# A change to a kernel

A Trainium2 kernel in raw Bass. Each change is traced through the code before it is run; then its result is given, and at the end why.

## The inputs

The reference program's inputs, by name, type and shape:

~~~text
x: float32 [16, 128, 256]
ctx_2048: float32 [16, 128, 256]
L0_attn_norm1_w: float32 [256]
L0_attn_left_W: float32 [256, 256]
L0_attn_left_b: float32 [256]
L0_attn_right_W: float32 [256, 256]
L0_attn_right_b: float32 [256]
L0_attn_conv_w: float32 [4, 256]
L0_attn_conv_b: float32 [256]
L0_attn_ga_W: float32 [256, 256]
L0_attn_ga_b: float32 [256]
L0_attn_gx_W: float32 [256, 256]
L0_attn_gx_b: float32 [256]
L0_attn_a_param: float32 [256]
L0_attn_out_W: float32 [256, 256]
L0_attn_out_b: float32 [256]
L0_attn_norm2_w: float32 [256]
L0_attn_up1_W: float32 [256, 768]
L0_attn_up1_b: float32 [768]
L0_attn_up2_W: float32 [256, 768]
L0_attn_up2_b: float32 [768]
L0_attn_down_W: float32 [768, 256]
L0_attn_down_b: float32 [256]
L0_xattn_ssm_kernel: float32 [16, 256]
L0_xattn_D: float32 [16]
L0_ffn_gate_w: float32 [64, 256]
L0_ffn_w_gate: float32 [64, 256, 176]
L0_ffn_w_up: float32 [64, 256, 176]
L0_ffn_w_down: float32 [64, 176, 256]
L0_ffn_sh_gate: float32 [352, 256]
L0_ffn_sh_up: float32 [352, 256]
L0_ffn_sh_down: float32 [256, 352]
~~~

## The kernel

This version passes the check below. Parts that the changes do not touch are left out, as marked.

~~~python
from contextlib import ExitStack
import concourse.bass as bass
from concourse import mybir
F32 = mybir.dt.float32
I32 = mybir.dt.int32
ALU = mybir.AluOpType
ACT = mybir.ActivationFunctionType
AX = mybir.AxisListType
P = 128
B, S, D = 16, 128, 256
T = B * S
C = D // P
G = 4
NB = B // G
TG = NB * S
F = 768
FJ = F // P
HD = 8
HEADS = S // HD
CH = 2 * HEADS
CH_DVE = 22
PAIRS = HD * (HD + 1) // 2
PW = PAIRS * NB
E, FE, CAP, TOPK = 64, 176, 64, 6
FH = FE // 2
FS = 352
FSC = [128, 128, 96]
EP = E // 2
FA = 64
FB = FH - FA
RING = 8
DRING = 6
WRING = 17
W_X2, W_CONV = 8, 3
ROW = D + 2 * E
NY = T * TOPK
HALF = TOPK * D // 2
NBLK = T // P
KW = P - 1 + D
DVE_SUMS = (3, 7, 11, 15)
POOL_SUMS = (2, 9)
PE_SUMS = tuple(b for b in range(NBLK) if b not in DVE_SUMS + POOL_SUMS)
EPS_RMS, EPS_LN, LRU_C = 1e-8, 1e-5, 8.0
COLS = {}
# ... lines 45 to 47 left out
NCOLS = sum(n for _, n in COLS.values())
DOFF = [sum(HD - k for k in range(d)) for d in range(HD)]
class Steps:
    def __init__(self, sem, per):
        self.sem, self.per = sem, per
    def begin(self, g):
        self.base, self.n = self.per * g, 0
    def did(self, ins):
        ins.then_inc(self.sem, 1)
        self.n += 1
        return self.base + self.n
    def end(self):
        assert self.n == self.per, (self.n, self.per)
class Shared:
    pass
def build(nc, x, ctx_in, cols_in, outb_in, downb_in, d_in, kpad_in, wlr_in, wg_in, wo_in, wup_in, wdn_in,
# ... lines 64 to 69 left out
    v.rows_dram = nc.dram_tensor("rows_dram", (T + P, ROW), F32, kind="Internal").ap()
    v.taps_dram = nc.dram_tensor("taps_dram", (HEADS, KW), F32, kind="Internal").ap()
    v.y_dram = nc.dram_tensor("y_dram", (NY, D), F32, kind="Internal").ap()
    v.u_dram = nc.dram_tensor("u_dram", (T, D), F32, kind="Internal").ap()
    with ExitStack() as stack:
        def sb(name, shape, dt=F32):
            return stack.enter_context(nc.sbuf_tensor(name, shape, dt))
        def sem(name):
            return stack.enter_context(nc.semaphore(name))
# ... lines 79 to 81 left out
        v.ident = sb("ident", [P, P])
        v.zeros = sb("zeros", [P, HALF])
# ... lines 84 to 93 left out
        v.x3T = sb("x3T", [P, C, TG])
        v.votes = sb("votes", [P, NB, E])
        v.cand = sb("cand", [E, CAP + TG])
        v.sgl = sb("sgl", [P, 2, TG])
# ... lines 98 to 103 left out
        v.prob = sb("prob", [P, EP])
# ... lines 105 to 107 left out
        at = [0]
        def take(n, region=None):
            v = (arena if region is None else region)[:, at[0]:at[0] + n]
            at[0] += n
            return v
# ... lines 113 to 140 left out
        at[0] = at_left
        v.tmp = take(2 * CH * HD * NB).rearrange("p (t g n) -> p t g n", t=2, g=CH)
        def expert_weights(n, region):
            ring = []
            for _ in range(n):
                gu = take(2 * C * 2 * FE, region).rearrange("p (e c n) -> p e c n", e=2, c=C)
                ring.append((gu, take(3 * D, region).rearrange("p (k n) -> p k n", k=3)))
            return ring
        at[0] = 0
        v.ring = expert_weights(2, wextra)
        at[0] = 0
        v.ring += expert_weights(W_X2, arena)
        assert at[0] <= at_x2
        v.ring += expert_weights(W_CONV, arena)
        assert at[0] <= at_conv
        v.ring += expert_weights(WRING - 2 - W_X2 - W_CONV, arena)
        v.u = sb("u", [P, NB, D])
        v.xg = [take(ROW) for _ in range(2)]
        for t in (v.x2, v.u):
            v.xg += [t[:].rearrange("p b n -> p (b n)")[:, k * ROW:(k + 1) * ROW] for k in range(2)]
        xgx = sb("xgx", [P, RING - 6, ROW])
        v.xg += [xgx[:, k, :] for k in range(RING - 6)]
        at[0] = 0
        sgl, x3T = v.sgl[:].rearrange("p k n -> p (k n)"), v.x3T[:].rearrange("p c n -> p (c n)")
        v.he = take(2 * (2 * FA + 4 * FB), sgl).rearrange("p (k n) -> p k n", k=2)
        v.sge = take(2 * FE, sgl).rearrange("p (k n) -> p k n", k=2)
        at[0] = 0
        v.heT = take(2 * 2 * P, x3T).rearrange("p (k f n) -> p k f n", k=2, f=2)
        v.xgT = take(2 * C * P, x3T).rearrange("p (k c n) -> p k c n", k=2, c=C)
        v.dout = v.shh[:].rearrange("p f n -> p (f n)").rearrange("p (r n) -> p r n", r=DRING)
        at[0] = 0
        yin = take(NBLK * TOPK * D).rearrange("p (k n) -> p k n", k=NBLK)
        v.yin = [yin[:, k, :] for k in range(NBLK)]
        v.ysum = take(len(DVE_SUMS + POOL_SUMS) * D).rearrange("p (k n) -> p k n", k=len(DVE_SUMS + POOL_SUMS))
        at[0] = (WRING - 4) * (2 * C * 2 * FE + 3 * D)
        v.yu = v.fin = take(NBLK * D).rearrange("p (k n) -> p k n", k=NBLK)
        v.us = sb("us", [P, NB, D])
# ... lines 178 to 190 left out
        v.ss1, v.rms1, v.inv1 = st[:, 0], st[:, 1], st[:, 2]
        v.ss2, v.rms2, v.inv2 = st[:, 3], st[:, 4], st[:, 5]
        v.sdA, v.isA, v.sdB, v.isB, v.mx, v.sm = (st[:, k] for k in range(6, 12))
        v.tb = [stack.enter_context(nc.psum_tensor(f"tb{k}", [P, 512], F32)) for k in range(2)]
        v.mb = [stack.enter_context(nc.psum_tensor(f"mb{k}", [P, 512], F32)) for k in range(4)]
        v.kb = [stack.enter_context(nc.psum_tensor(f"kb{k}", [P, 512], F32)) for k in range(2)]
        names = """consts_in x_in ctx_in_s idn flip_s turned toep_s tables lru_s tnum_s shw_in zero_out
            w_lr w_gates w_out w_up w_down taps_in taps_s taps_out kv_ready conv_done conv_evac
            ss1_s rms1_s inv1_s xn_s x_tr xT_s lr_done left_s right_s cvs gates_done gate_s act_a th_s dve_h
            mult_s lr_s out_done xo_s xs_s x1_s ss2_s rms2_s x1n_s x1_tr x1T_s up_done gelu_s h_s down_done y_s
            lnA_s sdA_s x2_s x2_tr q_s qstep qpool o_tr u_s lnB_s sdB_s x3_s x3_tr x3T_s logit_done logit_read exp_s
            dve_r rows_s rows_out vote_tr voteT_s pick_s pickT_s idx_s shu_done shg_s shh_s shd_done sh_s sums_out
            prob_s rank_s yi_s u_in pool_f sum_pool g_tr gT_s gu_done sg_s he_s ht_done heT_s dn_done dout_s sum_pe sum_dve stats_s aggr_s fsd f_s out_s isA_s isB_s isF_s shF_s mx_s consts_s ybase_s""".split()
        for n, count in (("load", WRING), ("gat", RING), ("scat", DRING)):
            names += [f"{n}{k}" for k in range(count)]
        v.s = {n: sem(n) for n in names}
# ... lines 207 to 212 left out
def col(v, name, k, p=P):
    o, n = COLS[name]
    assert k < n
    return v.cols[0:p, o + k:o + k + 1]
def conv_bank(v, h, head):
    if head and h >= 12:
        return (v.tb[0], v.tb[1], v.kb[1], v.mb[0])[h - 12]
    return v.mb[h % 4]
def wait(e, sem, value):
    if not (isinstance(value, int) and value <= 0):
        e.wait_ge(sem, value)
def wait_apart(e, v, sem, value):
    if not isinstance(value, int):
        value = e.to_reg(value)
        e.wait_ge(v.s["consts_s"], 1)
    e.wait_ge(sem, value)
def over_groups(e, step):
    step(0, None, None)
    step(1, 0, None)
    for g in range(2, G):
        step(g, g - 1, g - 2)
    step(None, G - 1, G - 2)
def sync_program(nc, block, v):
    s = v.s
    @block.sync
    def _(e):
        def load_x(g):
            if not (isinstance(g, int) and g == 0):
                wait_apart(e, v, s["xn_s"], 4 * g)
                wait(e, s["xo_s"], g)
                wait(e, s["xs_s"], 2 * g)
            e.dma_start(v.xin, v.x[bass.ds(g * NB, NB), :, :].rearrange("b s d -> s b d")).then_inc(s["x_in"], 16)
        def load_ctx(g):
            if not (isinstance(g, int) and g == 0):
                wait_apart(e, v, s["kv_ready"], 4 * g)
            e.dma_start(v.ctxT[:], v.ctx_in[bass.ds(g, 1)].rearrange("o p c n -> (o p) c n")).then_inc(s["ctx_in_s"], 16)
# ... lines 249 to 270 left out
        for k in range(8):
            for h in range(2):
                e.dma_start(yv[:, 2 * k:2 * k + 2, h * HALF:(h + 1) * HALF], v.zeros[:, None, :].to_broadcast((P, 2, HALF)))\
                    .then_inc(s["zero_out"], 16)
        load_ctx(1)
        for g in range(2, G):
            load_x(g)
            load_ctx(g)
        def load_pair(p, place, name):
            e.dma_start(place[0], v.wgu_in[p:p + 1].rearrange("o p e c n -> (o p) e c n")).then_inc(s[name], 16)
            for f in range(2):
                e.dma_start(place[1][f * FA:(f + 1) * FA, 0:2, :], v.wd_in[p:p + 1, 0:FA, :, f, :].rearrange("o r e n -> (o r) e n"))\
                    .then_inc(s[name], 16)
            e.dma_start(place[1][0:4 * FB, 2, :], v.wd_in[p:p + 1, FA:FH].rearrange("o r e f n -> (o r e f) n")).then_inc(s[name], 16)
        for p in range(2):
            load_pair(p, v.ring[p], f"load{p}")
        e.wait_ge(s["x2_s"], 4 * G)
        for p in range(2, 2 + W_X2):
            load_pair(p, v.ring[p], f"load{p}")
        e.wait_ge(s["conv_done"], HEADS * G)
        for p in range(2 + W_X2, 2 + W_X2 + W_CONV):
            load_pair(p, v.ring[p], f"load{p}")
        e.wait_ge(s["o_tr"], 2 * G)
        for p in range(2 + W_X2 + W_CONV, WRING):
            load_pair(p, v.ring[p], f"load{p}")
        for p in range(WRING, EP):
            e.wait_ge(s["dn_done"], p - WRING + 1)
            load_pair(p, v.ring[p % WRING], f"load{p % WRING}")
        e.wait_ge(s["sums_out"], 16 * G)
        e.wait_ge(s["dn_done"], WRING)
        e.dma_start(v.yu, v.u_dram.rearrange("(b s) d -> s b d", s=P)).then_inc(s["u_in"], 16)
        for r in range(DRING):
            e.wait_ge(s[f"scat{r}"], 16 * len(range(r, EP, DRING)))
        for b in range(NBLK):
            e.dma_start(v.yin[b], v.y_dram[b * P * TOPK:(b + 1) * P * TOPK, :].rearrange("(s k) d -> s (k d)", k=TOPK)).then_inc(s[f"load{b}"], 16)
        for b in range(NBLK):
            e.wait_ge(s["f_s"], b + 1)
            e.dma_start(v.out[b], v.fin[:, b, :]).then_inc(s["out_s"], 16)
        e.wait_ge(s["out_s"], 16 * NBLK)
HDVE = 12
RDVE = 8
QSTEPS = 2 * HD - 1
QPART = 3
PDVE = 17
LAG = 4
def pool_program(nc, block, v):
    s = v.s
    psteps = Steps(s["qpool"], QSTEPS)
    @block.gpsimd
    def _(e):
        e.memset(v.zeros[:], 0.0).then_inc(s["idn"], 1)
        e.memset(v.ident[:], 0.0).then_inc(s["idn"], 1)
        e.wait_ge(s["idn"], 2)
        e.affine_select(out=v.ident[:], in_=v.ident[:], compare_op=ALU.not_equal, fill=1.0, base=0,
                        pattern=[[-1, P]], channel_multiplier=1).then_inc(s["idn"], 1)
        e.memset(v.flip[:], 0.0).then_inc(s["flip_s"], 1)
# ... lines 327 to 330 left out
        e.iota(v.trash[:], pattern=[[1, 1]], base=T, channel_multiplier=1,
               allow_small_or_imprecise_dtypes=True).then_inc(s["tnum_s"], 1)
        e.dma_start(v.rows_dram[T:T + P, :], v.zeros[:, 0:ROW]).then_inc(s["rows_out"], 16)
        e.wait_ge(s["consts_in"], 16 * 3)
        def products(gt, hb):
            wait(e, s["ctx_in_s"], 16 * gt + 16)
            wait(e, s["conv_done"], HEADS * gt + 4 * (hb - 1))
            cx = v.ctxT[:].rearrange("p c (h n) -> p c h n", h=HEADS)[:, :, 4 * hb:4 * hb + 4, :]
            for d in range(HD):
                n = (HD - d) * NB
                last = e.tensor_tensor(v.kv[:, hb % 2, :, :, DOFF[d] * NB:DOFF[d] * NB + n],
                                       cx[:, :, :, 0:n], cx[:, :, :, d * NB:d * NB + n], ALU.mult)
            last.then_inc(s["kv_ready"], 1)
# ... lines 344 to 376 left out
        def rows_out(g):
            wait(e, s["rows_s"], g + 1)
            e.dma_start(v.rows_dram[bass.ds(g * TG, TG), :].rearrange("(b s) n -> s b n", s=S), v.rows[:])\
                .then_inc(s["rows_out"], 16)
        def store_sums(g):
            wait(e, s["sh_s"], 2 * g + 2)
            e.dma_start(v.u_dram.rearrange("(b s) d -> s b d", s=S)[:, bass.ds(g * NB, NB), :], v.us[:]).then_inc(s["sums_out"], 16)
        over_groups(e, step)
        def gather(p):
            r = p % RING
            if p >= RING:
                e.wait_ge(s["g_tr"], p - RING + 1)
                e.wait_ge(s["yi_s"], p - RING + 1)
                e.wait_ge(s["prob_s"], p - RING + 1)
            e.indirect_dma_start(out=v.xg[r], out_offset=None, in_=v.rows_dram[:, :],
                                 in_offset=bass.IndirectOffsetOnAxis(ap=v.idx_all[:, p:p + 1], axis=0))\
                .then_inc(s[f"gat{r}"], 16)
        def scatter(p):
            r = p % DRING
            e.wait_ge(s["dout_s"], p + 1)
            e.wait_ge(s["yi_s"], p + 1)
            e.indirect_dma_start(out=v.y_dram[:, :], out_offset=bass.IndirectOffsetOnAxis(ap=v.y_all[:, p:p + 1], axis=0),
                                 in_=v.dout[:, r, :], in_offset=None, bounds_check=NY - 1, oob_is_err=False)\
                .then_inc(s[f"scat{r}"], 16)
# ... lines 401 to 405 left out
        store_sums(G - 1)
        e.wait_ge(s["zero_out"], 16 * 16)
        for i in range(EP + LAG):
            if i + RING < EP:
# ... lines 410 to 412 left out
        def added(ins):
            ins.then_inc(s["pool_f"], 1)
        for n, b in enumerate(POOL_SUMS):
            y, o = v.yin[b], block_sum(v, b)
            e.wait_ge(s[f"load{b}"], y_landed(b))
            e.wait_ge(s["u_in"], 16)
            added(e.tensor_tensor(y[:, 0:HALF], y[:, 0:HALF], y[:, HALF:2 * HALF], ALU.add))
# ... lines 420 to 425 left out
def act_program(nc, block, v):
    s = v.s
    mb, kb = v.mb, v.kb
    @block.scalar
    def _(e):
        def softplus():
            o, n = COLS["a_param"]
            ap = v.cols[:, o:o + n]
            e.wait_ge(s["consts_in"], 16 * 3)
            e.activation(v.lru[:, 0], ap, ACT.Abs).then_inc(s["lru_s"], 1)
            e.wait_ge(s["lru_s"], 1)
            e.activation(v.lru[:, 0], v.lru[:, 0], ACT.Exp, scale=-1.0).then_inc(s["lru_s"], 1)
            e.wait_ge(s["lru_s"], 2)
            e.wait_ge(s["consts_s"], 1)
            e.activation(v.lru[:, 0], v.lru[:, 0], ACT.Ln, bias=v.one[:]).then_inc(s["lru_s"], 1)
            e.activation(v.lru[:, 2], ap, ACT.Relu).then_inc(s["lru_s"], 1)
        def silu_shared(g, f):
            n, bank = FSC[f], (mb[0], mb[2], kb[0])[f]
            wait(e, s["shu_done"], (g * len(FSC) + f) * 2 + 1)
            if f >= 2:
                wait(e, s["shh_s"], g * len(FSC) + f - 1)
            e.activation(v.sgl[0:n, f % 2, :], bank[0:n, :], ACT.Silu).then_inc(s["shg_s"], 1)
        def taps_turned(n0, banks):
            for n, bank in enumerate(banks):
                e.wait_ge(s["turned"], n0 + n + 1)
                e.activation(v.toep[:, 2 * (n0 + n):2 * (n0 + n) + 2, :], bank[:].rearrange("p (h n) -> p h n", h=2), ACT.Copy)\
                    .then_inc(s["toep_s"], 1)
        def step(gh, gt, gs):
            head, tail = gh is not None, gt is not None
            def conv_out(h):
                wait(e, s["conv_done"], HEADS * gt + h + 1)
                e.activation(v.ycv[:, :, h, :], conv_bank(v, h, head)[:, 0:C * PW].rearrange("p (c n) -> p c n", c=C), ACT.Copy)\
                    .then_inc(s["conv_evac"], 1)
            def mean_square(src, dst, name):
                for b in range(NB):
                    last = e.activation(v.xn[:, b, :], src[:, b, :], ACT.Square, accum_out=dst[:, b:b + 1])
                last.then_inc(s[name], 1)
            def norm_root(g):
                wait(e, s["x_in"], 16 * g + 16)
                wait(e, s["x1_tr"], 2 * g)
                mean_square(v.xin, v.ss1, "ss1_s")
                wait(e, s["ss1_s"], g + 1)
                e.wait_ge(s["consts_s"], 1)
                e.activation(v.rms1, v.ss1, ACT.Sqrt, scale=1.0 / D, bias=v.eps_rms[:]).then_inc(s["rms1_s"], 1)
# ... lines 470 to 533 left out
            if tail:
                wait(e, s["lnB_s"], gt + 1)
                e.activation(v.sdB, v.mv[:, 1, :, 1], ACT.Sqrt, bias=v.eps_ln[:]).then_inc(s["sdB_s"], 1)
                for k in range(2):
                    wait(e, s["x3_tr"], 2 * gt + k + 1)
                    if gs is not None:
                        wait(e, s["shu_done"], 2 * len(FSC) * (gs + 1))
                    e.activation(v.x3T[:, :, k * 2 * S:(k + 1) * 2 * S].rearrange("p c (b s) -> p b c s", b=2),
                                 v.tb[k][:].rearrange("p (b c s) -> p b c s", b=2, c=C), ACT.Copy)\
                        .then_inc(s["x3T_s"], 1)
            if tail:
                wait(e, s["logit_read"], gt + 1)
                e.activation(v.logit[:], v.logit[:], ACT.Exp).then_inc(s["exp_s"], 1)
        over_groups(e, step)
        for f in range(len(FSC)):
            silu_shared(G - 1, f)
        def hidden_columns(p):
            e.wait_ge(s["ht_done"], p + 1)
            if p >= 2:
                e.wait_ge(s["dn_done"], p - 1)
            e.activation(v.heT[:, p % 2], mb[2 + p % 2][:, 0:2 * P].rearrange("p (f n) -> p f n", f=2), ACT.Copy)\
                .then_inc(s["heT_s"], 1)
        def row_columns(p):
            e.wait_ge(s["g_tr"], p + 1)
            if p >= 2:
                e.wait_ge(s["gu_done"], p - 1)
            e.activation(v.xgT[:, p % 2], v.tb[p % 2][:, 0:C * P].rearrange("p (c n) -> p c n", c=C), ACT.Copy)\
                .then_inc(s["gT_s"], 1)
        def gate(p):
            e.wait_ge(s["gu_done"], p + 1)
            if p >= 2:
                e.wait_ge(s["he_s"], p - 1)
            e.activation(v.sge[:, p % 2, :], mb[p % 2][:, 0:FE], ACT.Silu).then_inc(s["sg_s"], 1)
        for i in range(EP + 3):
            if i >= 3:
                hidden_columns(i - 3)
            if i < EP:
                row_columns(i)
            if 1 <= i <= EP:
                gate(i - 1)
        def deviation(b):
            e.wait_ge(s["aggr_s"], b + 1)
            e.activation(v.sdF[:, b:b + 1], v.mvF[:, b, 1:2], ACT.Sqrt, bias=v.eps_ln[:]).then_inc(s["fsd"], 1)
        def normalise(b):
            e.wait_ge(s["shF_s"], b + 1)
            e.activation(v.fin[:, b, :], block_sum(v, b), ACT.Identity, bias=v.shF[:, b:b + 1], scale=v.isF[:, b:b + 1])\
                .then_inc(s["f_s"], 1)
# ... lines 581 to 585 left out
def y_landed(b):
    return 64 * len(range(b, EP, WRING)) + 16
def block_sum(v, b):
    if b in DVE_SUMS + POOL_SUMS:
        return v.ysum[:, (DVE_SUMS + POOL_SUMS).index(b), :]
    return (v.tb + v.mb + v.kb)[PE_SUMS.index(b) % 8][:, 0:D]
def pe_program(nc, block, v):
    s = v.s
    tb, mb, kb = v.tb, v.mb, v.kb
    @block.tensor
    def _(e):
        def transposes(src, k, done, banks=tb):
            for b in range(2):
                for c in range(C):
                    last = e.transpose(banks[k][:, (b * C + c) * P:(b * C + c + 1) * P], src[:, 2 * k + b, c * P:(c + 1) * P],
                                       v.ident[:])
            last.then_inc(s[done], 1)
        def dense(bank, w, n0, rhs, done):
            for c in range(C):
                last = e.matmul(bank, w[:, c, n0:n0 + P], rhs[:, c, :], start=(c == 0), stop=(c == C - 1))
            last.then_inc(s[done], 1)
        def keep_clock(bank, n):
            for _ in range(n):
                e.matmul(bank[:], v.ident[:], v.zeros[:, 0:512], start=True, stop=True)
        e.wait_ge(s["idn"], 3)
        keep_clock(mb[0], 8)
        NF = len(FSC)
        def shared_up(g, f, free):
            n, banks = FSC[f], ((mb[0], mb[1]), (mb[2], mb[3]), (kb[0], kb[1]))[f]
            for k in range(2):
                wait(e, *free[k])
                for c in range(C):
                    last = e.matmul(banks[k][0:n, :], v.wsh[:, c, k * FS + f * P:k * FS + f * P + n],
                                    v.x3T[:, c, :], start=(c == 0), stop=(c == C - 1))
                last.then_inc(s["shu_done"], 1)
        def shared_down(g, banks):
            for k in banks:
                for b in range(2):
                    for f, n in enumerate(FSC):
                        t0 = (2 * k + b) * S
                        last = e.matmul(kb[k][:, b * D:(b + 1) * D], v.shh[0:n, f, t0:t0 + S], v.wshd[0:n, f, :],
                                        start=(f == 0), stop=(f == NF - 1))
                last.then_inc(s["shd_done"], 1)
        def votes_by_expert(g):
            for b in range(NB):
                last = e.transpose(kb[0][0:E, b * S:(b + 1) * S], v.votes[:, b, :], v.ident[:])
            last.then_inc(s["vote_tr"], 1)
        def turn_taps(n0, banks):
            for n, bank in enumerate(banks):
                e.matmul(bank[:], v.flip[:], v.hankel[:, 2 * (n0 + n):2 * (n0 + n) + 2, :], start=True, stop=True).then_inc(s["turned"], 1)
        def step(gh, gt, gs):
            head, tail = gh is not None, gt is not None
            def conv(h):
                if h % 4 == 0:
                    wait(e, s["kv_ready"], 4 * gt + h // 4 + 1)
                o = conv_bank(v, h, head)
                k = v.kv[:, h // 4 % 2, :, h % 4, :]
                e.matmul(o[:, 0:PW], v.toep[:, h, 0:P], k[:, 0, :], start=True, stop=True)
                e.matmul(o[:, PW:2 * PW], v.toep[:, h, P:2 * P], k[:, 0, :], start=True, stop=False)
                e.matmul(o[:, PW:2 * PW], v.toep[:, h, 0:P], k[:, 1, :], start=False, stop=True)\
                    .then_inc(s["conv_done"], 1)
            def features(g):
                wait(e, s["xn_s"], 4 * g + 4)
                for k in range(2):
                    transposes(v.xn, k, "x_tr", mb)
# ... lines 651 to 759 left out
            elif gs is not None:
# ... lines 761 to 763 left out
                shared_down(gs, [0, 1])
            def down(blocks, done):
                for k, b in blocks:
                    for j in range(FJ):
                        t0 = (2 * k + b) * S
                        last = e.matmul(kb[k][:, b * D:(b + 1) * D], v.mlp[:, j, t0:t0 + S], v.wdn[:, j, :],
                                        start=(j == 0), stop=(j == FJ - 1))
                if done:
                    last.then_inc(s["down_done"], 1)
# ... lines 773 to 821 left out
        e.wait_ge(s["pick_s"], PDVE * (G - 1) + 17)
        e.transpose(tb[0][:, 0:E], v.firstd[:].rearrange("p k n -> p (k n)"), v.ident[0:E, 0:E]).then_inc(s["pickT_s"], 1)
        shared_down(G - 1, [1])
        e.wait_ge(s["idx_s"], 2)
        e.wait_ge(s["sh_s"], 2 * G)
        e.wait_ge(s["shh_s"], NF * G)
        def place_rows(p):
            e.wait_ge(s[f"gat{p % RING}"], 16 * (p // RING) + 16)
            if p >= 2:
                e.wait_ge(s["gT_s"], p - 1)
            for c in range(C):
                last = e.transpose(tb[p % 2][:, c * P:(c + 1) * P], v.xg[p % RING][:, c * P:(c + 1) * P], v.ident[:])
            last.then_inc(s["g_tr"], 1)
        def gate_up(p):
            wgu = v.ring[p % WRING][0]
            e.wait_ge(s["gT_s"], p + 1)
            e.wait_ge(s[f"load{p % WRING}"], 64 * (p // WRING) + 64)
            if p >= 2:
                e.wait_ge(s["he_s"], p - 1)
            for c in range(C):
                for x in range(2):
                    last = e.matmul(mb[p % 2][x * CAP:(x + 1) * CAP, 0:2 * FE], v.xgT[:, p % 2, c, x * CAP:(x + 1) * CAP],
                                    wgu[:, x, c, :], start=(c == 0), stop=(c == C - 1))
            last.then_inc(s["gu_done"], 1)
        def hidden_turned(p):
            e.wait_ge(s["he_s"], p + 1)
            if p >= 2:
                e.wait_ge(s["heT_s"], p - 1)
            for f, n in enumerate((2 * FA, 4 * FB)):
                last = e.transpose(mb[2 + p % 2][0:n, f * P:(f + 1) * P], v.he[:, p % 2, 2 * FA * f:2 * FA * f + n], v.ident[:])
            last.then_inc(s["ht_done"], 1)
        def down(p):
            wd = v.ring[p % WRING][1]
            e.wait_ge(s["heT_s"], p + 1)
            if p >= 2:
                e.wait_ge(s["dout_s"], p - 1)
            for x in range(2):
                e.matmul(kb[p % 2][x * CAP:(x + 1) * CAP, 0:D], v.heT[:, p % 2, 0, x * CAP:(x + 1) * CAP], wd[:, x, :],
                         start=True, stop=False)
            last = e.matmul(kb[p % 2][:, 0:D], v.heT[0:4 * FB, p % 2, 1, :], wd[0:4 * FB, 2, :], start=False, stop=True)
            last.then_inc(s["dn_done"], 1)
        for i in range(EP + 3):
            if i < EP:
                place_rows(i)
            if 1 <= i <= EP:
                gate_up(i - 1)
            if i >= 3:
                down(i - 3)
            if 2 <= i <= EP + 1:
                hidden_turned(i - 2)
        e.wait_ge(s["dout_s"], EP)
        for n, b in enumerate(PE_SUMS):
            if n >= 8:
                e.wait_ge(s["f_s"], PE_SUMS[n - 8] + 1)
            e.wait_ge(s[f"load{b}"], y_landed(b))
            e.wait_ge(s["u_in"], 16)
            e.matmul(block_sum(v, b), v.ident[:], v.yu[:, b, :], start=True, stop=False)
            for k in range(TOPK):
                last = e.matmul(block_sum(v, b), v.ident[:], v.yin[b][:, k * D:(k + 1) * D], start=False, stop=(k == TOPK - 1))
            last.then_inc(s["sum_pe"], 1)
def query_products(e, v, steps, part):
    n_part = part.stop - part.start
    WIDE = HD * NB
# ... lines 885 to 887 left out
    tmp = v.tmp[:, :, part]
    def pair_of(ap, at, step, n):
        return bass.AP(ap.tensor, ap.offset + at, [list(ap.ap[0]), [step, 2], list(ap.ap[-2]), [1, n]])
    def both(d, low):
        n = (HD - d) * NB
        lo = tmp[:, low]
        hop = (CH * WIDE) * (1 - 2 * low)
        yd = y[:, :, DOFF[d] * NB:DOFF[d] * NB + n]
        wait(e, steps.sem, steps.base + steps.n)
        steps.did(e.tensor_tensor(pair_of(lo, d * NB, hop - d * NB, n), pair_of(q, 0, d * NB, n), pair_of(yd, 0, 0, n), ALU.mult))
    def diagonal():
        steps.did(e.tensor_tensor(acc, q, y[:, :, 0:WIDE], ALU.mult))
    def middle():
        d = HD // 2
        n = d * NB
        yd = y[:, :, DOFF[d] * NB:DOFF[d] * NB + n]
        wait(e, steps.sem, steps.base + steps.n)
        steps.did(e.tensor_tensor(pair_of(tmp[:, 0], n, -n, n), pair_of(q, 0, n, n), pair_of(yd, 0, 0, n), ALU.mult))
    def add(t, behind):
        wait(e, steps.sem, steps.base + steps.n - behind)
        steps.did(e.tensor_tensor(acc, acc, tmp[:, t], ALU.add))
# ... lines 909 to 914 left out
def dve_program(nc, block, v):
    s = v.s
    tb, mb, kb = v.tb, v.mb, v.kb
    hsteps, rsteps, qsteps = Steps(s["dve_h"], HDVE), Steps(s["dve_r"], RDVE), Steps(s["qstep"], QSTEPS)
    psteps = Steps(s["pick_s"], PDVE)
    NF = len(FSC)
    @block.vector
    def _(e):
# ... lines 923 to 936 left out
        def norm_apply(dst, src, inv, done):
            for b in range(NB):
                e.tensor_scalar(dst[:, b, :], src[:, b, :], inv[:, b:b + 1], None, ALU.mult).then_inc(s[done], 1)
        def feature_copy(k, name, done, banks=tb):
            for c in range(C):
                e.tensor_scalar(v.xT[:, c, k * 2 * S:(k + 1) * 2 * S].rearrange("p (b s) -> p b s", b=2),
                                banks[k][:].rearrange("p (b c s) -> p b c s", b=2, c=C)[:, :, c, :],
                                col(v, name, c), None, ALU.mult).then_inc(s[done], 1)
        def votes_in(g):
            psteps.begin(g)
            wait(e, s["vote_tr"], g + 1)
            e.tensor_copy(v.cand[:, CAP:], kb[0][0:E, :]).then_inc(s["voteT_s"], 1)
            wait_apart(e, v, s["voteT_s"], g + 1)
        def rounds(a, b):
            for k in range(a, b):
                m = v.first[:, 8 * k:8 * k + 8]
                if k:
                    wait_apart(e, v, psteps.sem, psteps.base + psteps.n)
                n = psteps.did(e.max(m, v.cand[:]))
                wait_apart(e, v, psteps.sem, n)
                n = psteps.did(e.match_replace(v.cand[:], m, v.cand[:], 0.0))
        def keep_first():
            wait(e, psteps.sem, psteps.base + psteps.n)
            psteps.did(e.tensor_copy(v.cand[:, 0:CAP], v.first[:]))
            psteps.end()
        def shared_rows(g, f):
            n, bank = FSC[f], (mb[1], mb[3], kb[1])[f]
            wait(e, s["shg_s"], NF * g + f + 1)
            wait(e, s["shu_done"], (NF * g + f) * 2 + 2)
            e.tensor_tensor(v.shh[0:n, f, :], bank[0:n, :], v.sgl[0:n, f % 2, :], ALU.mult).then_inc(s["shh_s"], 1)
        def shared_sums(g):
            wait(e, s["sums_out"], 16 * g)
            for k in range(2):
                wait(e, s["shd_done"], 2 * g + k + 1)
                e.tensor_tensor(v.us[:, 2 * k:2 * k + 2, :], kb[k][:].rearrange("p (b n) -> p b n", b=2),
                                v.rows[:, 2 * k:2 * k + 2, 0:D], ALU.add).then_inc(s["sh_s"], 1)
# ... lines 973 to 998 left out
        def step(gh, gt, gs):
            head, tail = gh is not None, gt is not None
            def norm_one(g):
                wait(e, s["rms1_s"], g + 1)
                e.reciprocal(v.inv1, v.rms1).then_inc(s["inv1_s"], 1)
                wait(e, s["inv1_s"], g + 1)
                norm_apply(v.xn, v.xin, v.inv1, "xn_s")
            def features(g):
                for k in range(2):
                    wait(e, s["x_tr"], 2 * g + k + 1)
                    feature_copy(k, "norm1", "xT_s", mb)
# ... lines 1010 to 1013 left out
            if tail:
# ... lines 1015 to 1017 left out
                for b in range(NB):
                    e.tensor_scalar(v.x2[:, b, :], v.xs[:, b, :], v.mv[:, 0, b, 0:1], v.isA[:, b:b + 1],
                                    ALU.subtract, ALU.mult).then_inc(s["x2_s"], 1)
            if head:
                if not tail:
# ... lines 1023 to 1027 left out
                    e.tensor_scalar(v.lru[:, 1], v.lru[:, 0], -LRU_C, None, ALU.mult)
                    e.tensor_scalar(v.lru[:, 0], v.lru[:, 0], LRU_C, None, ALU.mult).then_inc(s["lru_s"], 1)
            if gs is not None and not head:
                top_six(gs)
            if head:
# ... lines 1033 to 1037 left out
                for k in range(1, 4):
                    for c in range(C):
                        o = v.cv[:, c, :].rearrange("p (b n) -> p b n", b=NB)
                        wait(e, s["cvs"], 8 * gh + 2 * k - 1 + c)
                        e.scalar_tensor_tensor(out=o, in0=v.rtv[:, c, :, k:k + S], scalar=col(v, "conv_w", C * k + c),
                                               in1=o, op0=ALU.mult, op1=ALU.add).then_inc(s["cvs"], 1)
            if tail:
                for k in range(2):
                    wait(e, s["x2_tr"], 2 * gt + k + 1)
                    e.tensor_copy(v.q.rearrange("p c h (i b) -> p b c (h i)", b=NB)[:, 2 * k:2 * k + 2],
                                  tb[k][:].rearrange("p (b c s) -> p b c s", b=2, c=C)).then_inc(s["q_s"], 1)
            if gs is not None:
                if head:
# ... lines 1051 to 1054 left out
            if head:
# ... lines 1056 to 1071 left out
                for c in range(C):
# ... lines 1073 to 1077 left out
                    wait(e, s["left_s"], 2 * gh + c + 1)
                    e.tensor_tensor(v.left[:, c, :], v.left[:, c, :], v.hs[:, c, :], ALU.mult).then_inc(s["lr_s"], 1)
            if gs is not None and head:
                shared_rows(gs, 0)
# ... lines 1082 to 1107 left out
            if head:
                for j in range(FJ):
# ... lines 1110 to 1115 left out
                    e.scalar_tensor_tensor(out=v.mlp[:, j, :], in0=mb[(2 * j + 1) % 4][:], scalar=col(v, "up2_b", j),
                                           in1=v.gl[:, j % 2, :], op0=ALU.add, op1=ALU.mult).then_inc(s["h_s"], 1)
                    for f in parts[QPART * j:QPART * j + QPART]:
                        f()
# ... lines 1120 to 1132 left out
            if tail:
# ... lines 1134 to 1151 left out
                for b in range(NB):
                    e.tensor_scalar(v.rows[:, b, 0:D], v.u[:, b, :], v.mv[:, 1, b, 0:1], v.isB[:, b:b + 1],
                                    ALU.subtract, ALU.mult).then_inc(s["x3_s"], 1)
            def residual(k):
                wait(e, s["down_done"], 2 * gh + k + 1)
                wait(e, s["xs_s"], 2 * gh + 2)
                e.tensor_tensor(v.xs[:, 2 * k:2 * k + 2, :], kb[k][:].rearrange("p (b n) -> p b n", b=2),
                                v.xs[:, 2 * k:2 * k + 2, :], ALU.add).then_inc(s["y_s"], 1)
                wait(e, s["y_s"], 2 * gh + k + 1)
                for b in range(2 * k, 2 * k + 2):
                    last = e.bn_stats(v.bn[:, 0, b, :], v.xs[:, b, :])
                return last
# ... lines 1164 to 1198 left out
def epilogue(nc, e, v, last_sums):
    s = v.s
    tb, mb, kb = v.tb, v.mb, v.kb
    e.wait_ge(s["pickT_s"], 1)
    for x in range(2):
        rows = slice(x * CAP, (x + 1) * CAP)
        e.tensor_scalar(v.idx_all[rows, 0:EP], tb[0][rows, x:E:2], v.trash[rows], None, ALU.min).then_inc(s["idx_s"], 1)
    e.wait_ge(s["idx_s"], 2)
    e.tensor_scalar(v.ybase[:], v.idx_all[:], float(TOPK), None, ALU.mult).then_inc(s["ybase_s"], 1)
    last_sums()
    def chances(p):
        r = p % RING
        e.wait_ge(s[f"gat{r}"], 16 * (p // RING) + 16)
        for x in range(2):
            last = e.tensor_copy(v.prob[x * CAP:(x + 1) * CAP, p:p + 1],
                                 v.xg[r][x * CAP:(x + 1) * CAP, D + 2 * p + x:D + 2 * p + x + 1])
        last.then_inc(s["prob_s"], 1)
        for x in range(2):
            if 2 * p + x:
                last = e.tensor_reduce(v.rank[x * CAP:(x + 1) * CAP, p:p + 1],
                                       v.xg[r][x * CAP:(x + 1) * CAP, D + E:D + E + 2 * p + x], AX.X, ALU.add)
        last.then_inc(s["rank_s"], 1)
    def places(p):
        e.wait_ge(s["ybase_s"], 1)
        e.wait_ge(s["rank_s"], p + 1)
        e.tensor_tensor(v.y_all[:, p:p + 1], v.ybase[:, p:p + 1], v.rank[:, p:p + 1], ALU.add).then_inc(s["yi_s"], 1)
    def hidden(p):
        e.wait_ge(s["sg_s"], p + 1)
        if p >= 2:
            e.wait_ge(s["ht_done"], p - 1)
        up = mb[p % 2][:, FE:2 * FE].rearrange("p (f r) -> p f r", f=2)
        sg = v.sge[:, p % 2, :].rearrange("p (f r) -> p f r", f=2)
        he = v.he[:, p % 2, 0:2 * FA].rearrange("p (f r) -> p f r", f=2)
        e.tensor_tensor(he, up[:, :, 0:FA], sg[:, :, 0:FA], ALU.mult)
        he = v.he[:, p % 2, 2 * FA:].rearrange("p (r e f) -> p e f r", e=2, f=2)
        for x in range(2):
            last = e.scalar_tensor_tensor(out=he[:, x], in0=up[:, :, FA:FH], scalar=v.half[:, x:x + 1], in1=sg[:, :, FA:FH],
                                          op0=ALU.mult, op1=ALU.mult)
        last.then_inc(s["he_s"], 1)
    def weighted(p):
        e.wait_ge(s["dn_done"], p + 1)
        if p >= DRING:
            e.wait_ge(s[f"scat{p % DRING}"], 16 * (p // DRING))
        e.wait_ge(s["prob_s"], p + 1)
        e.tensor_scalar(v.dout[:, p % DRING, :], kb[p % 2][:, 0:D], v.prob[:, p:p + 1], None, ALU.mult)\
            .then_inc(s["dout_s"], 1)
    for i in range(EP + LAG):
        if i < EP:
            chances(i)
        if i >= LAG:
            weighted(i - LAG)
        if 1 <= i <= EP:
            hidden(i - 1)
            places(i - 1)
    def statistics(b):
        if b in DVE_SUMS:
            e.wait_ge(s[f"load{b}"], y_landed(b))
            n = 2 * DVE_SUMS.index(b)
            e.tensor_reduce(block_sum(v, b), v.yin[b].rearrange("p (k d) -> p d k", k=TOPK), AX.X, ALU.add).then_inc(s["sum_dve"], 1)
            e.wait_ge(s["sum_dve"], n + 1)
            e.wait_ge(s["u_in"], 16)
            e.tensor_tensor(block_sum(v, b), block_sum(v, b), v.yu[:, b, :], ALU.add).then_inc(s["sum_dve"], 1)
            e.wait_ge(s["sum_dve"], n + 2)
        elif b in POOL_SUMS:
            e.wait_ge(s["sum_pool"], POOL_SUMS.index(b) + 1)
        else:
            e.wait_ge(s["sum_pe"], PE_SUMS.index(b) + 1)
        e.bn_stats(v.bnF[:, b, :], block_sum(v, b)).then_inc(s["stats_s"], 1)
    def spread(b):
        e.wait_ge(s["stats_s"], b + 1)
        e.bn_aggr(v.mvF[:, b, :], v.bnF[:, b, :]).then_inc(s["aggr_s"], 1)
    def scales(b):
        e.wait_ge(s["fsd"], b + 1)
        e.reciprocal(v.isF[:, b:b + 1], v.sdF[:, b:b + 1]).then_inc(s["isF_s"], 1)
    def shifts(b):
        e.wait_ge(s["isF_s"], b + 1)
        e.scalar_tensor_tensor(out=v.shF[:, b:b + 1], in0=v.mvF[:, b, 0:1], scalar=-1.0, in1=v.isF[:, b:b + 1],
                               op0=ALU.mult, op1=ALU.mult).then_inc(s["shF_s"], 1)
    for b in range(NBLK + 1):
        if b < NBLK:
# ... lines 1279 to 1285 left out
def _by_chunk(np_, a):
    return np_.ascontiguousarray(a.reshape(-1, P, a.shape[-1]).transpose(1, 0, 2))
def kernel(**inputs):
# ... lines 1289 to 1293 left out
    at = lambda n: a["L0_attn_" + n]
# ... lines 1295 to 1299 left out
    both = lambda m, n: _by_chunk(_np, _np.concatenate([at(m), at(n)], axis=1))
# ... lines 1301 to 1320 left out
    for name, w in arrays.items():
        w = _np.ascontiguousarray(w)
        feeds[f"in_{name}_dram"] = w
        args.append(nc.dram_tensor(f"in_{name}_dram", w.shape, _mybir.dt.from_np(w.dtype), kind="ExternalInput").ap())
    args.append(nc.dram_tensor("out_0_dram", (B, S, D), F32, kind="ExternalOutput").ap())
# ... lines 1326 to 1329 left out
~~~

## The check

Each version is built for the chip and then run in the instruction-level simulator with its race detector on. The run must end, and the outputs must be finite and agree with the reference within bounds. A version can fail by a data race, a semaphore race, a deadlock, NaN or inf, wrong values, a read of memory that it has not written, or a refusal by the build. The simulator fills memory that was never written with NaN and refuses most reads of bytes that still belong to an earlier tile. The race detector takes semaphore waits and drains, with what follows from them, as order. Queue order serves between TensorE's matmuls and transposes, except in the row-tile case below; on another engine it does not order a compute instruction's write after an earlier compute instruction's read, whatever the distance. It also counts as data races, when nothing orders them, two engines on one PSUM bank and 32-partition quadrant, reads included; two matmuls from different row tiles of one tiling mode into one bank and quadrant; and two Pool instructions in which different Q7 cores both read or both write the same 16 partitions, the cores being counted from each operand's start partition. A wait on an engine's compute instruction covers its earlier compute instructions. Most reads of SBUF or PSUM bytes last written under another tensor's name are refused, padding included.

## Change 1, to the kernel above

~~~diff
--- before.py
+++ after.py
@@ -162,11 +162,14 @@
         v.xg += [xgx[:, k, :] for k in range(RING - 6)]
         at[0] = 0
         sgl, x3T = v.sgl[:].rearrange("p k n -> p (k n)"), v.x3T[:].rearrange("p c n -> p (c n)")
-        v.he = take(2 * (2 * FA + 4 * FB), sgl).rearrange("p (k n) -> p k n", k=2)
+        v.he = take(DEEP * (2 * FA + 4 * FB), sgl).rearrange("p (k n) -> p k n", k=DEEP)
         v.sge = take(2 * FE, sgl).rearrange("p (k n) -> p k n", k=2)
         at[0] = 0
-        v.heT = take(2 * 2 * P, x3T).rearrange("p (k f n) -> p k f n", k=2, f=2)
-        v.xgT = take(2 * C * P, x3T).rearrange("p (k c n) -> p k c n", k=2, c=C)
+        v.heT = [take(2 * P, x3T).rearrange("p (f n) -> p f n", f=2) for _ in range(DEEP - 1)]
+        v.xgT = [take(C * P, x3T).rearrange("p (c n) -> p c n", c=C) for _ in range(DEEP - 1)]
+        at[0] = 0
+        v.heT.append(take(2 * P, v.zeros).rearrange("p (f n) -> p f n", f=2))
+        v.xgT.append(take(C * P, v.zeros).rearrange("p (c n) -> p c n", c=C))
         v.dout = v.shh[:].rearrange("p f n -> p (f n)").rearrange("p (r n) -> p r n", r=DRING)
         at[0] = 0
         yin = take(NBLK * TOPK * D).rearrange("p (k n) -> p k n", k=NBLK)
@@ -194,6 +197,9 @@
         v.tb = [stack.enter_context(nc.psum_tensor(f"tb{k}", [P, 512], F32)) for k in range(2)]
         v.mb = [stack.enter_context(nc.psum_tensor(f"mb{k}", [P, 512], F32)) for k in range(4)]
         v.kb = [stack.enter_context(nc.psum_tensor(f"kb{k}", [P, 512], F32)) for k in range(2)]
+        v.row_bank = [v.tb[k][:, 0:2 * P] for k in range(2)]
+        v.turn_bank = [v.mb[2 + k][:, 0:2 * P] for k in range(2)]
+        v.down_bank = [v.kb[k][:, 0:D] for k in range(2)]
         names = """consts_in x_in ctx_in_s idn flip_s turned toep_s tables lru_s tnum_s shw_in zero_out
             w_lr w_gates w_out w_up w_down taps_in taps_s taps_out kv_ready conv_done conv_evac
             ss1_s rms1_s inv1_s xn_s x_tr xT_s lr_done left_s right_s cvs gates_done gate_s act_a th_s dve_h
@@ -276,12 +282,16 @@
         for g in range(2, G):
             load_x(g)
             load_ctx(g)
-        def load_pair(p, place, name):
+        def load_gate_up(p, place, name):
             e.dma_start(place[0], v.wgu_in[p:p + 1].rearrange("o p e c n -> (o p) e c n")).then_inc(s[name], 16)
+        def load_down(p, place, name):
             for f in range(2):
                 e.dma_start(place[1][f * FA:(f + 1) * FA, 0:2, :], v.wd_in[p:p + 1, 0:FA, :, f, :].rearrange("o r e n -> (o r) e n"))\
                     .then_inc(s[name], 16)
             e.dma_start(place[1][0:4 * FB, 2, :], v.wd_in[p:p + 1, FA:FH].rearrange("o r e f n -> (o r e f) n")).then_inc(s[name], 16)
+        def load_pair(p, place, name):
+            load_gate_up(p, place, name)
+            load_down(p, place, name)
         for p in range(2):
             load_pair(p, v.ring[p], f"load{p}")
         e.wait_ge(s["x2_s"], 4 * G)
@@ -293,9 +303,13 @@
         e.wait_ge(s["o_tr"], 2 * G)
         for p in range(2 + W_X2 + W_CONV, WRING):
             load_pair(p, v.ring[p], f"load{p}")
-        for p in range(WRING, EP):
-            e.wait_ge(s["dn_done"], p - WRING + 1)
-            load_pair(p, v.ring[p % WRING], f"load{p % WRING}")
+        for p in range(WRING, EP + 4):
+            if p < EP:
+                e.wait_ge(s["gu_done"], p - WRING + 1)
+                load_gate_up(p, v.ring[p % WRING], f"load{p % WRING}")
+            if p - 4 >= WRING:
+                e.wait_ge(s["dn_done"], p - 4 - WRING + 1)
+                load_down(p - 4, v.ring[(p - 4) % WRING], f"load{(p - 4) % WRING}")
         e.wait_ge(s["sums_out"], 16 * G)
         e.wait_ge(s["dn_done"], WRING)
         e.dma_start(v.yu, v.u_dram.rearrange("(b s) d -> s b d", s=P)).then_inc(s["u_in"], 16)
@@ -312,7 +326,8 @@
 QSTEPS = 2 * HD - 1
 QPART = 3
 PDVE = 17
-LAG = 4
+LAG = 6
+DEEP = 3
 def pool_program(nc, block, v):
     s = v.s
     psteps = Steps(s["qpool"], QSTEPS)
@@ -549,28 +564,29 @@
             silu_shared(G - 1, f)
         def hidden_columns(p):
             e.wait_ge(s["ht_done"], p + 1)
-            if p >= 2:
-                e.wait_ge(s["dn_done"], p - 1)
-            e.activation(v.heT[:, p % 2], mb[2 + p % 2][:, 0:2 * P].rearrange("p (f n) -> p f n", f=2), ACT.Copy)\
+            if p >= DEEP:
+                e.wait_ge(s["dn_done"], p - DEEP + 1)
+            e.activation(v.heT[p % DEEP], v.turn_bank[p % 2].rearrange("p (f n) -> p f n", f=2), ACT.Copy)\
                 .then_inc(s["heT_s"], 1)
         def row_columns(p):
             e.wait_ge(s["g_tr"], p + 1)
-            if p >= 2:
-                e.wait_ge(s["gu_done"], p - 1)
-            e.activation(v.xgT[:, p % 2], v.tb[p % 2][:, 0:C * P].rearrange("p (c n) -> p c n", c=C), ACT.Copy)\
+            if p >= DEEP:
+                e.wait_ge(s["gu_done"], p - DEEP + 1)
+            e.activation(v.xgT[p % DEEP], v.row_bank[p % 2].rearrange("p (c n) -> p c n", c=C), ACT.Copy)\
                 .then_inc(s["gT_s"], 1)
         def gate(p):
             e.wait_ge(s["gu_done"], p + 1)
             if p >= 2:
                 e.wait_ge(s["he_s"], p - 1)
             e.activation(v.sge[:, p % 2, :], mb[p % 2][:, 0:FE], ACT.Silu).then_inc(s["sg_s"], 1)
-        for i in range(EP + 3):
-            if i >= 3:
-                hidden_columns(i - 3)
+        e.wait_ge(s["zero_out"], 16 * 16)
+        for i in range(EP + 4):
             if i < EP:
                 row_columns(i)
-            if 1 <= i <= EP:
-                gate(i - 1)
+            if 2 <= i < EP + 2:
+                gate(i - 2)
+            if i >= 4:
+                hidden_columns(i - 4)
         def deviation(b):
             e.wait_ge(s["aggr_s"], b + 1)
             e.activation(v.sdF[:, b:b + 1], v.mvF[:, b, 1:2], ACT.Sqrt, bias=v.eps_ln[:]).then_inc(s["fsd"], 1)
@@ -830,7 +846,7 @@
             if p >= 2:
                 e.wait_ge(s["gT_s"], p - 1)
             for c in range(C):
-                last = e.transpose(tb[p % 2][:, c * P:(c + 1) * P], v.xg[p % RING][:, c * P:(c + 1) * P], v.ident[:])
+                last = e.transpose(v.row_bank[p % 2][:, c * P:(c + 1) * P], v.xg[p % RING][:, c * P:(c + 1) * P], v.ident[:])
             last.then_inc(s["g_tr"], 1)
         def gate_up(p):
             wgu = v.ring[p % WRING][0]
@@ -840,7 +856,7 @@
                 e.wait_ge(s["he_s"], p - 1)
             for c in range(C):
                 for x in range(2):
-                    last = e.matmul(mb[p % 2][x * CAP:(x + 1) * CAP, 0:2 * FE], v.xgT[:, p % 2, c, x * CAP:(x + 1) * CAP],
+                    last = e.matmul(mb[p % 2][x * CAP:(x + 1) * CAP, 0:2 * FE], v.xgT[p % DEEP][:, c, x * CAP:(x + 1) * CAP],
                                     wgu[:, x, c, :], start=(c == 0), stop=(c == C - 1))
             last.then_inc(s["gu_done"], 1)
         def hidden_turned(p):
@@ -848,27 +864,28 @@
             if p >= 2:
                 e.wait_ge(s["heT_s"], p - 1)
             for f, n in enumerate((2 * FA, 4 * FB)):
-                last = e.transpose(mb[2 + p % 2][0:n, f * P:(f + 1) * P], v.he[:, p % 2, 2 * FA * f:2 * FA * f + n], v.ident[:])
+                last = e.transpose(v.turn_bank[p % 2][0:n, f * P:(f + 1) * P], v.he[:, p % DEEP, 2 * FA * f:2 * FA * f + n], v.ident[:])
             last.then_inc(s["ht_done"], 1)
         def down(p):
             wd = v.ring[p % WRING][1]
             e.wait_ge(s["heT_s"], p + 1)
             if p >= 2:
                 e.wait_ge(s["dout_s"], p - 1)
+            bank, heT = v.down_bank[p % 2], v.heT[p % DEEP]
             for x in range(2):
-                e.matmul(kb[p % 2][x * CAP:(x + 1) * CAP, 0:D], v.heT[:, p % 2, 0, x * CAP:(x + 1) * CAP], wd[:, x, :],
+                e.matmul(bank[x * CAP:(x + 1) * CAP, :], heT[:, 0, x * CAP:(x + 1) * CAP], wd[:, x, :],
                          start=True, stop=False)
-            last = e.matmul(kb[p % 2][:, 0:D], v.heT[0:4 * FB, p % 2, 1, :], wd[0:4 * FB, 2, :], start=False, stop=True)
+            last = e.matmul(bank, heT[0:4 * FB, 1, :], wd[0:4 * FB, 2, :], start=False, stop=True)
             last.then_inc(s["dn_done"], 1)
-        for i in range(EP + 3):
+        for i in range(EP + 6):
             if i < EP:
                 place_rows(i)
-            if 1 <= i <= EP:
-                gate_up(i - 1)
-            if i >= 3:
-                down(i - 3)
-            if 2 <= i <= EP + 1:
-                hidden_turned(i - 2)
+            if 2 <= i < EP + 2:
+                gate_up(i - 2)
+            if i >= 6:
+                down(i - 6)
+            if 4 <= i < EP + 4:
+                hidden_turned(i - 4)
         e.wait_ge(s["dout_s"], EP)
         for n, b in enumerate(PE_SUMS):
             if n >= 8:
@@ -1224,13 +1241,13 @@
         e.tensor_tensor(v.y_all[:, p:p + 1], v.ybase[:, p:p + 1], v.rank[:, p:p + 1], ALU.add).then_inc(s["yi_s"], 1)
     def hidden(p):
         e.wait_ge(s["sg_s"], p + 1)
-        if p >= 2:
-            e.wait_ge(s["ht_done"], p - 1)
+        if p >= DEEP:
+            e.wait_ge(s["ht_done"], p - DEEP + 1)
         up = mb[p % 2][:, FE:2 * FE].rearrange("p (f r) -> p f r", f=2)
         sg = v.sge[:, p % 2, :].rearrange("p (f r) -> p f r", f=2)
-        he = v.he[:, p % 2, 0:2 * FA].rearrange("p (f r) -> p f r", f=2)
+        he = v.he[:, p % DEEP, 0:2 * FA].rearrange("p (f r) -> p f r", f=2)
         e.tensor_tensor(he, up[:, :, 0:FA], sg[:, :, 0:FA], ALU.mult)
-        he = v.he[:, p % 2, 2 * FA:].rearrange("p (r e f) -> p e f r", e=2, f=2)
+        he = v.he[:, p % DEEP, 2 * FA:].rearrange("p (r e f) -> p e f r", e=2, f=2)
         for x in range(2):
             last = e.scalar_tensor_tensor(out=he[:, x], in0=up[:, :, FA:FH], scalar=v.half[:, x:x + 1], in1=sg[:, :, FA:FH],
                                           op0=ALU.mult, op1=ALU.mult)
@@ -1240,16 +1257,17 @@
         if p >= DRING:
             e.wait_ge(s[f"scat{p % DRING}"], 16 * (p // DRING))
         e.wait_ge(s["prob_s"], p + 1)
-        e.tensor_scalar(v.dout[:, p % DRING, :], kb[p % 2][:, 0:D], v.prob[:, p:p + 1], None, ALU.mult)\
+        e.tensor_scalar(v.dout[:, p % DRING, :], v.down_bank[p % 2], v.prob[:, p:p + 1], None, ALU.mult)\
             .then_inc(s["dout_s"], 1)
     for i in range(EP + LAG):
         if i < EP:
             chances(i)
+        if 2 <= i < EP + 2:
+            hidden(i - 2)
+        if i < EP:
+            places(i)
         if i >= LAG:
             weighted(i - LAG)
-        if 1 <= i <= EP:
-            hidden(i - 1)
-            places(i - 1)
     def statistics(b):
         if b in DVE_SUMS:
             e.wait_ge(s[f"load{b}"], y_landed(b))
~~~

### Trace

1. The diff, hunk by hunk.
   - build, buffers: `he` gets DEEP slots in `sgl`. `heT` and `xgT` become lists, two entries in `x3T` and the third in `zeros`.
   - build, banks: `row_bank`, `turn_bank` and `down_bank` name column slices of `tb`, `mb[2:4]` and `kb`.
   - sync: `load_pair` is split. For pairs 17 to 31, gate/up reloads on `gu_done` and down reloads on `dn_done`, four trips later.
   - Constants: LAG goes from 4 to 6, and DEEP is 3.
   - ACT: slots modulo 3, a `zero_out` wait, lags 0/2/4.
   - PE: slots modulo 3, lags 0/2/6/4.
   - DVE: `he` modulo 3, lags 0/2/0/6, with `places` in its own trip.

2. Do the buffers fit? FH = 88 and FB = 24, so one `he` slot is 128 + 96 = 224 floats. Three take 672, and `sge` takes 2*176 = 352, in all 1024, against `sgl` with 2*TG = 1024. In `x3T`, two `heT` of 256 and two `xgT` of 256 make 1024 = C*TG. In `zeros`, 256 + 256 = 512 of HALF = 768. `DEEP` is a module name, set before `build` is called. `at[0] = 0` is set again before `yin`. The fit is exact and nothing overlaps.

3. Who still uses `sgl` and `x3T` when the new slots are written? `sge` now reaches columns 800 to 1023. The last readers of `sgl` are the DVE `shared_rows`, counted by `shh_s`. PE executes `e.wait_ge(s["shh_s"], NF * G)` before its loop, and both `gate(0)` (through `gu_done`) and `hidden(0)` (through `sg_s`) follow PE. The printed `x3T` readers are PE matmuls queued before `place_rows(0)`, and `row_columns` waits `g_tr`. Ordered.

4. Can ACT overwrite `zeros` while something still reads it? The first write there is `row_columns(2)`, the next `hidden_columns(2)`.
   - The sync loop issues 8*2 = 16 DMAs of 16 each, and ACT waits `zero_out` for 256, the full total, so all have finished reading.
   - `keep_clock` matmuls as printed are earlier on PE than the transposes of `place_rows(2)`, and `g_tr >= 3` covers them.
   - The Pool DMA of `v.zeros[:, 0:ROW]` into the trash rows raises `rows_out`. The gathers read that DRAM tensor. Their wait would be in lines left out before the gather loop, so the text does not show it; the gathers themselves are unchanged and depend on that data. A gather ordered after those rows land also orders `gat` → `g_tr` → ACT after this DMA's read.
   - Pool's memset is before all of these through `idn`. The bytes keep the name `zeros`, and each third slot is written by ACT before PE reads it.

5. Do the slot guards match depth three?
   - `row_columns(3)` reuses `xgT[0]` and waits `gu_done >= 1`, so `gate_up(0)` has read it; p = 31 waits 29, meaning `gate_up(28)`.
   - `hidden(3)` reuses `he` slot 0 with `ht_done >= 1`, the transpose of pair 0.
   - `hidden_columns(3)` waits `dn_done >= 1`, so `down(0)` is finished with `heT[0]`; p = 16 waits 14, meaning `down(13)`.
   - `sge` stays at two slots: `gate(2)` waits `he_s >= 1`.

   Each wait names the exact previous user.

6. Are PSUM banks still exclusive? They remain two deep.
   - `place_rows(p)` waits `gT_s >= p - 1`, the ACT read of pair p-2.
   - `gate_up(p)` waits `he_s >= p - 1`; `hidden(p-2)` had waited `sg_s`, so both readers of `mb[p % 2]` are done.
   - `hidden_turned(p)` waits `heT_s >= p - 1`, and `down(p)` waits `dout_s >= p - 1`.
   - ACT's `gate(p)` and DVE's `hidden(p)` on one bank are separated by `sg_s`.

   The Trainium skill's PSUM page requires separation by bank and quadrant, and these waits give it. The slices have the old columns: 2*P = C*P = 256 and D = 256. Matmul shapes and start flags are unchanged, so the accumulation groups keep their has_written pattern.

7. Does the split load break a semaphore count? Slot 0 carries pairs 0 and 17. `load_gate_up(17)` issues after `gu_done >= 1`, when PE has passed its wait for 64. It adds 16, and `load_down(17)` adds 48 at trip 21. `gate_up(17)` waits 128, the full sum, so no partial mixture can satisfy it. The DMA page warns of sums shared by transfers in flight; a wait for the whole total avoids that. `y_landed(0)` = 64*2 + 16 = 144 and `y_landed(15)` = 80 still agree. Only `place[0]` is overwritten on `gu_done`, and only `place[1]` on `dn_done`; `down(17)` follows PE's own wait for 128.

8. Can sync hold PE up for ever? `load_down(17)` is preceded by gate/up loads 18 to 21, which need at most `gu_done >= 5`, and needs `dn_done >= 1`. PE reaches `gate_up(4)` at trip 6 and `down(0)` at trip 6, while `gate_up(17)` is at trip 19. At the last, `load_down(31)` at trip 35 needs `dn_done >= 15`, that is `down(14)` at PE trip 20; `gate_up(31)` is at trip 33. All 15 down loads are issued, 21 to 35.

9. Is there a cycle among the compute queues? At PE trip i:
   - `gate_up(i-2)` needs `row_columns(i-2)` at ACT trip i-2 and `hidden(i-4)` at DVE trip i-2.
   - `down(i-6)` needs `hidden_columns(i-6)` at ACT trip i-2 and `weighted(i-8)` at DVE trip i-2.
   - `hidden_turned(i-4)` needs `hidden(i-4)`, also at DVE trip i-2.

   In return, ACT trip i-2 needs `place_rows(i-2)`, `gate_up(i-4)` and `hidden_turned(i-6)`, all at PE trip i-2, and `gate_up(i-5)` at i-3. DVE trip i-2 needs `sg_s` of pair i-4 from ACT trip i-2 and `dn_done` of pair i-8 from PE trip i-2. Within a trip, ACT's `gate` follows only its row copy, and every return edge to PE goes to an earlier trip. No cycle.

10. Pool: its loop runs EP + LAG = 38 trips; the scatter call line is left out. `weighted(6)` needs `scat0 >= 16`, i.e. `scatter(0)`. With a lag of 6 that is Pool trip 6, behind `gather(14)`, which needs `g_tr >= 7`, `yi_s >= 7` and `prob_s >= 7`. Those come from trip 6 of PE and DVE, while `weighted(6)` is DVE trip 12. `places(p)` in its own trip waits `rank_s >= p + 1` from `chances(p)` just ahead. Open by progress.

11. Loop ends: ACT runs 36 trips, so `hidden_columns` ends at 31; PE runs 38, so `down` ends at 31, `gate_up` at trip 33 and `hidden_turned` at 35; DVE's `weighted` ends at 31. The final sums wait `dout_s >= 32`, after every bank reader. `yu` covers arena slots 13 and 14, pairs 15 and 16, and `dn_done >= 17` still covers both.

12. Nothing found fails. The riskiest new access is ACT writing `zeros`, closed by `e.wait_ge(s["zero_out"], 16 * 16)` with the `g_tr` chain. The residue lies in unprinted readers of `zeros` and the unprinted gather waits. The forecast is that the version passes.

Verdict before the run: it passes the check (chance of passing: 89 in 100).

### Result

The version passed the check. It also gave the right result on a Trainium2 chip.

## Why change 1 passed

A near version failed with a data race:

~~~text
PsumBankConflict: PSUM bank conflict (core 0): Activation READ(tb0) and the earlier PE WRITE(tb0) both use PSUM bank 0, partitions 0-31, and nothing orders them: the earlier instruction is PE instruction #818 and engine Activation is only synchronized with PE instructions through #814.
Prior Instruction I-2940 :  PE Matmult out=[dt.float32@tb0_set+384:[[512, 128], [1, 128]]] in=[dt.float32@ident_set:[[128, 128], [1, 128]], dt.float32@x2_set+128:[[1024, 128], [1, 128]]] start_tensor_calc=True stop_tensor_calc=True is_transpose=True tile_size=(128, 128) tile_position=(0, 0)  update:S[g_tr]++1
[cut]
~~~

From that version to this one (the hunks that bear on the fault; 5 others are left out):

~~~diff
--- before.py
+++ after.py
@@ -198,7 +198,7 @@
         v.mb = [stack.enter_context(nc.psum_tensor(f"mb{k}", [P, 512], F32)) for k in range(4)]
         v.kb = [stack.enter_context(nc.psum_tensor(f"kb{k}", [P, 512], F32)) for k in range(2)]
-        v.row_bank = (v.tb[0][:, 0:2 * P], v.tb[1][:, 0:2 * P], v.tb[0][:, 2 * P:4 * P])
-        v.turn_bank = (v.mb[3][:, 0:2 * P], v.tb[1][:, 2 * P:4 * P], v.mb[3][:, 2 * P:4 * P])
-        v.down_bank = (v.kb[0][:, 0:D], v.kb[1][:, 0:D], v.kb[0][:, D:2 * D])
+        v.row_bank = [v.tb[k][:, 0:2 * P] for k in range(2)]
+        v.turn_bank = [v.mb[2 + k][:, 0:2 * P] for k in range(2)]
+        v.down_bank = [v.kb[k][:, 0:D] for k in range(2)]
         names = """consts_in x_in ctx_in_s idn flip_s turned toep_s tables lru_s tnum_s shw_in zero_out
             w_lr w_gates w_out w_up w_down taps_in taps_s taps_out kv_ready conv_done conv_evac
@@ -573,5 +573,5 @@
             if p >= DEEP:
                 e.wait_ge(s["gu_done"], p - DEEP + 1)
-            e.activation(v.xgT[p % DEEP], v.row_bank[p % DEEP].rearrange("p (c n) -> p c n", c=C), ACT.Copy)\
+            e.activation(v.xgT[p % DEEP], v.row_bank[p % 2].rearrange("p (c n) -> p c n", c=C), ACT.Copy)\
                 .then_inc(s["gT_s"], 1)
         def gate(p):
@@ -844,8 +844,8 @@
         def place_rows(p):
             e.wait_ge(s[f"gat{p % RING}"], 16 * (p // RING) + 16)
-            if p >= DEEP:
-                e.wait_ge(s["gT_s"], p - DEEP + 1)
+            if p >= 2:
+                e.wait_ge(s["gT_s"], p - 1)
             for c in range(C):
-                last = e.transpose(v.row_bank[p % DEEP][:, c * P:(c + 1) * P], v.xg[p % RING][:, c * P:(c + 1) * P], v.ident[:])
+                last = e.transpose(v.row_bank[p % 2][:, c * P:(c + 1) * P], v.xg[p % RING][:, c * P:(c + 1) * P], v.ident[:])
             last.then_inc(s["g_tr"], 1)
         def gate_up(p):
~~~

The easiest place to break was PSUM. SBUF slots go three deep with `DEEP`, but only eight banks exist, so transposed rows, turned hidden values and down products keep two banks each. `v.row_bank = [v.tb[k][:, 0:2 * P] for k in range(2)]` puts adjacent pairs in different banks, and in `place_rows` the lines `if p >= 2:` / `e.wait_ge(s["gT_s"], p - 1)` hold pair p until ACT has copied pair p-2 out of that bank.

The near version cut two half-banks from `tb[0]` for pairs 0 and 2 modulo `DEEP`, and waited only `if p >= DEEP:`. Its message names a PE transpose to `tb0_set+384` from `x2_set+128`. That is column chunk c=1 (256 + 128) of its third row bank, fed from `v.xg[2]`: most likely `place_rows(2)`, which had no `gT_s` wait. The ACT read is then likely `row_columns(0)`, ordered after PE only through `g_tr` >= 1. Disjoint columns do not help.

The deciding rule is in the check, the message and the Trainium skill's PSUM page: two engines on one bank and quadrant must be ordered. In the passing version `gT_s` >= 1 before `place_rows(2)` supplies that order. The SBUF third slots are closed by `zero_out` at 256 with the `g_tr` chain, by PE's `shh_s` wait before its loop for `he`, and by the modulo-3 waits.

The trace in hindsight. The forecast was right. Step 6 decided it: the banks stay two deep and `gT_s >= p - 1` covers the bank's previous reader, exactly what the near version lacked.

Step 4 is false in one detail: after `row_columns(2)` the next ACT write into `zeros` is `row_columns(5)` in trip 5, and `hidden_columns(2)` follows in trip 6. The `zero_out` wait stands before the loop, so the conclusion holds. Recounted: `sgl` 672 + 352 = 1024, `row_columns(31)` waits `gu_done` 29, `y_landed(0)` 144 and `y_landed(15)` 80, 15 down loads in trips 21 to 35, `dn_done` 15 at the last.

Step 4 left open the gathers' wait on the trash-row DMA, and step 10 relied on unprinted Pool lines for the scatter's trip. The pass settles both for the checked run: no race on `zeros` was reported and the loops ended.

To carry over. When a pipeline's SBUF slots are deepened, count its PSUM buffers by whole bank and quadrant rather than by column slice. Check that the writer's wait, from its first trips on, covers the last read by another engine of anything in that bank.
